# A change to a kernel

A Trainium2 kernel in raw Bass for eight cores. Each change is traced through the code before it is run; then its result is given, and at the end why.

## The inputs

From the reference program:

~~~python
kernel_name = 'mk_recurrent_d1_jaxref_4096_84cf19'
def setup_inputs(seed: int = 0):
    np.random.seed(seed)
    _w = jnp.asarray
    def _L0_attn_setup():
        import math
        import jax, jax.numpy as jnp
        import numpy as np
        NUM_HEADS = 32
        HIDDEN = 4096
        HEAD_DIM = HIDDEN // NUM_HEADS
        NEG_INF = -1e+30
        def _alibi_slopes(n: int) -> jnp.ndarray:
            cp2 = 2 ** math.floor(math.log2(n))
            base = 2.0 ** (-2.0 ** (-(math.log2(cp2) - 3)))
            slopes = base ** np.arange(1, cp2 + 1, dtype=np.float64)
            if cp2 != n:
                extra_base = 2.0 ** (-2.0 ** (-(math.log2(2 * cp2) - 3)))
                rem = min(cp2, n - cp2)
                extra = extra_base ** np.arange(1, 1 + 2 * rem, 2, dtype=np.float64)
                slopes = np.concatenate([slopes, extra])
            return jnp.asarray(slopes, dtype=jnp.float32)
        key = jax.random.key(seed)
        k1, k2, k3 = jax.random.split(key, 3)
        B, S = (2, 2048)
        hidden_states = jax.random.normal(k1, (B, S, HIDDEN), dtype=jnp.float32)
        Wqkv = jax.random.normal(k2, (HIDDEN, NUM_HEADS * HEAD_DIM + 2 * HEAD_DIM), dtype=jnp.float32) * 0.02
        Wo = jax.random.normal(k3, (HIDDEN, HIDDEN), dtype=jnp.float32) * 0.02
        return {'hidden_states': hidden_states, 'Wqkv': Wqkv, 'Wo': Wo}
    _L0_attn_in = _L0_attn_setup()
    def _L0_ffn_setup():
        import jax, jax.numpy as jnp
        import numpy as np
        HIDDEN = 4096
        INTER = 11008
        SPARSITY = 0.5
        def _ternary_weight(key, out_dim, in_dim, sparsity):
            k_mask, k_sign = jax.random.split(key)
            nonzero = jax.random.bernoulli(k_mask, 1.0 - sparsity, (out_dim, in_dim))
            sign = jnp.where(jax.random.bernoulli(k_sign, 0.5, (out_dim, in_dim)), 1.0, -1.0)
            return (nonzero * sign).astype(jnp.float32)
        key = jax.random.key(seed)
        kx, kg, ku, kd, ksg, ksu, ksd = jax.random.split(key, 7)
        x = jax.random.normal(kx, (4, 2048, HIDDEN), dtype=jnp.float32)
        Wg = _ternary_weight(kg, INTER, HIDDEN, SPARSITY)
        Wu = _ternary_weight(ku, INTER, HIDDEN, SPARSITY)
        Wd = _ternary_weight(kd, HIDDEN, INTER, SPARSITY)
        ag = jax.random.uniform(ksg, (INTER,), dtype=jnp.float32, minval=0.5, maxval=1.5) / np.sqrt(HIDDEN)
        au = jax.random.uniform(ksu, (INTER,), dtype=jnp.float32, minval=0.5, maxval=1.5) / np.sqrt(HIDDEN)
        ad = jax.random.uniform(ksd, (HIDDEN,), dtype=jnp.float32, minval=0.5, maxval=1.5) / np.sqrt(INTER)
        return {'x': x, 'Wg': Wg, 'Wu': Wu, 'Wd': Wd, 'ag': ag, 'au': au, 'ad': ad}
    _L0_ffn_in = _L0_ffn_setup()
    _d = {
        "L0_attn_hidden_states": _L0_attn_in["hidden_states"],
        "L0_attn_Wqkv": _L0_attn_in["Wqkv"],
        "L0_attn_Wo": _L0_attn_in["Wo"],
        "L0_ffn_Wg": _L0_ffn_in["Wg"],
        "L0_ffn_Wu": _L0_ffn_in["Wu"],
        "L0_ffn_Wd": _L0_ffn_in["Wd"],
        "L0_ffn_ag": _L0_ffn_in["ag"],
        "L0_ffn_au": _L0_ffn_in["au"],
        "L0_ffn_ad": _L0_ffn_in["ad"],
    }
    _x0 = _d["L0_attn_hidden_states"]
    _d["L0_attn_hidden_states"] = jax.random.normal(jax.random.fold_in(jax.random.key(seed), 1), (2, 4096, 4096), dtype=_x0.dtype)
    del _x0
    return _d
~~~

## The kernel

This version passes the check below. Parts that the changes do not touch are left out, as marked.

~~~python
import math
from contextlib import ExitStack
import numpy as np
import concourse.bass as bass
import concourse.mybir as mybir
from concourse.bass_utils import run_bass_kernel_spmd
F32 = mybir.dt.float32
BF16 = mybir.dt.bfloat16
AF = mybir.ActivationFunctionType
ALU = mybir.AluOpType
AX = mybir.AxisListType
B, S, HID, NH, DH, INTER = 2, 4096, 4096, 32, 128, 11008
HC = HID // 128
IC = INTER // 128
NBLK = S // 128
OWN = 32
TQ = NBLK * OWN
OTH = 128 - OWN
SCALE = 1.0 / math.sqrt(DH)
EPS = 1e-5
NEG = -1e30
NU = 2 * NH
SLOTS = 32
LAG = 4
RING = 4
TAIL = 5
def _alibi_slopes(n=NH):
    cp2 = 2 ** math.floor(math.log2(n))
    base = 2.0 ** (-(2.0 ** (-(math.log2(cp2) - 3))))
    slopes = base ** np.arange(1, cp2 + 1, dtype=np.float64)
    if cp2 != n:
        extra_base = 2.0 ** (-(2.0 ** (-(math.log2(2 * cp2) - 3))))
        rem = min(cp2, n - cp2)
        extra = extra_base ** np.arange(1, 1 + 2 * rem, 2, dtype=np.float64)
        slopes = np.concatenate([slopes, extra])
    return slopes.astype(np.float64)
SLOPES = _alibi_slopes()
NCH = (16, 32)
def width(half, c):
    return 512 - 32 * (c - 16 * half) if c >= 16 * half else 512
UOFF = ([], [])
UTOT = []
for _h in (0, 1):
    _o = 0
    for _c in range(NCH[_h]):
        UOFF[_h].append(_o)
        _o += width(_h, _c)
    UTOT.append(_o)
def cum(n):
    return 48 * (n // 2) + 16 * (n % 2)
def slot_chunk(n, t):
    if n < 0 or n >= NU:
        return None
    if n % 2 == 1:
        return t
    return t // 2 if t % 2 == 0 else None
M = {}
_c = 16512
def _put(name, nbytes):
    global _c
    M[name] = _c
    _c = (_c + nbytes + 31) // 32 * 32
_put("ones_bf", 256); _put("I_bf", 256); _put("idf", 512)
_put("ag_t", 344); _put("au_t", 344); _put("ad_t", 128)
_put("kpos", 128); _put("skp", 256); _put("mask", 128)
_put("bst", 384); _put("mv", 16); _put("varp", 8); _put("lcol", 8); _put("rstd", 8)
_put("mx", 16); _put("mhi", 8); _put("mlo", 8)
assert _c <= 19840, _c
M["xn"] = 19840
M["ktsb"] = 85376
M["vk"] = 93568
M["u0"] = 101760
M["u1"] = 119168
# ... lines 74 to 76 left out
M["rz"] = 181632
M["at"] = 183680
M["wring"] = 185728
M["sgs"] = 218496
M["hst"] = 222592
M["xtile"] = 101760
M["xntok"] = 134528
M["vT"] = 150912
M["wkv"] = 159104
M["xcv"] = 175488
assert M["xcv"] + 49152 <= 229344
M["atT"] = 101760
M["wo"] = 167296
M["sst"] = 183680
M["hA"] = 19840
M["hB"] = 191872
M["hC"] = 101760
# ... lines 94 to 96 left out
M["xE"] = 187776
assert M["xE"] + 4096 <= 191872 and M["hB"] + 18 * 2048 <= 229344
WDP = ((0, 22), (22, 44), (44, 65), (65, 86))
HLOADS = [("hA", 0, 10), ("hA", 10, 20), ("hA", 20, 30), ("hA", 30, 40),
          ("hB", 40, 49), ("hB", 49, 58),
          ("hC", 58, 67), ("hC", 67, 76), ("hC", 76, 86)]
S_BK = (4, 5)
PV_BK, RS_BK = 6, 7
def main_items():
    ffn = [(kind, ic) for ic in range(IC) for kind in ("g", "u")]
    items, done = [("q", 0)], 0
    total = len(ffn) + NH - 1 - TAIL
    for h in range(1, NH):
        upto = int(total * (2 * h - 1) / (NU + 1) - h) // 2 * 2
        items += ffn[done:upto] + [("q", h)]
        done = upto
    return items + ffn[done:]
ITEMS = main_items()
NPAIR = 32 * len(ITEMS)
def schedule():
    ev = [("ln", 0)]
    for i in range(32):
        if i + 1 < 32:
            ev.append(("ln", i + 1))
        ev.append(("nm", i))
        for g in range(8):
            ev.append(("tr", i, g))
        if i in (3, 7):
            ev.append(("kv", i // 4))
        if i >= 8 and (i - 8) % 3 == 2:
            ev.append(("kv", 2 + (i - 8) // 3))
    for q in range(8):
        ev.append(("vt", q))
    pos, released = 0, 0
    def main(upto):
        nonlocal pos
        if upto > pos:
            ev.append(("m", pos, upto))
            pos = upto
    def release():
        nonlocal released
        while released < pos // 32:
            ev.append(("rel", released))
            released += 1
    main(32)
    release()
    bound = 12
    total = NPAIR - 32 - 32 * TAIL
    for n in range(NU + 1):
        base = 32 + total * n // (NU + 1)
        share = 32 + total * (n + 1) // (NU + 1) - base - bound
        load = []
        for t in range(SLOTS):
            w = 300
            for m in (n - 1, n):
                c = slot_chunk(m, t)
                w += 0 if c is None else width(m % 2, c)
            load.append(w)
        acc = 0
        for t in range(SLOTS):
            ev.append(("pair", n, t))
            release()
            acc += load[t]
            main(base + share * acc // sum(load))
        main(base + share + 8)
        ev.append(("top", n))
        release()
        main(base + share + bound)
        ev.append(("spread", n))
    while pos < NPAIR:
        main(min(NPAIR, (pos // 32 + 1) * 32))
        release()
    return ev
def build_nc():
    nc = bass.Bass("TRN2", target_bir_lowering=False)
    def din(name, shape):
        return nc.dram_tensor(name, shape, F32, kind="ExternalInput").ap()
# ... lines 174 to 188 left out
    outT = nc.dram_tensor("outT", [HC, 128, TQ], F32, kind="ExternalOutput").ap()
    h_d = nc.dram_tensor("h_d", [IC, 128, TQ], BF16, kind="Internal").ap()
    at_d = nc.dram_tensor("at_d", [NH, 128, TQ], BF16, kind="Internal").ap()
    s_d = nc.dram_tensor("s_d", [HC, 128, TQ], F32, kind="Internal").ap()
    def sb(name, shape, dt, at=None, off=0):
        return nc.alloc_sbuf_tensor_at(name, shape, dt, offset=M[at or name] + off).ap()
    ones_bf = sb("ones_bf", [128, 128], BF16)
    I_bf = sb("I_bf", [128, 128], BF16)
# ... lines 197 to 203 left out
    bst = sb("bst", [128, 2, 48], F32)
    mv = sb("mv", [128, 2, 2], F32)
    varp = sb("varp", [128, 2, 1], F32)
    lcol = sb("lcol", [128, 2, 1], F32)
# ... lines 208 to 210 left out
    mlo = sb("mlo", [128, 4], BF16)
    xn = sb("xn", [128, HC, TQ], BF16)
    ktsb = sb("ktsb", [128, S], BF16)
    vk = sb("vk", [128, NBLK, 128], BF16)
    ub = [sb("u0", [128, UTOT[0]], F32), sb("u1", [128, UTOT[1]], F32)]
    pb = [sb("p0", [128, 2 * UTOT[0]], BF16, at="u0"),
          sb("p1", [128, 2 * UTOT[1]], BF16, at="u1")]
    acc = sb("acc", [128, 2, 512], F32)
    mb = sb("mb", [128, 2, 512], F32)
    qt = sb("qt", [128, 2, TQ], BF16)
    rz = sb("rz", [128, 512], F32)
    at = sb("at", [128, 2, 512], BF16)
    wring = sb("wring", [128, RING, HC, 128], BF16)
    sgs = sb("sgs", [128, 2, 512], F32)
    hst = sb("hst", [128, 2, TQ], BF16)
    xtile = sb("xtile", [128, 2, HID], F32)
    xntok = sb("xntok", [128, 2, HID], BF16)
    vT = sb("vT", [128, S], BF16)
    wkv = sb("wkv", [128, 2, HC, 128], BF16)
    xcv = [sb(f"xcv{i}", [128, HC, 384], BF16, at="xcv", off=i * 24576) for i in (0, 1)]
    atT = sb("atT", [128, NH, TQ], BF16)
    wo = sb("wo", [128, 2, HC, 128], BF16)
    sst = sb("sst", [128, 2, TQ], F32)
    hreg = {"hA": (sb("hA", [128, 40, TQ], BF16), 0),
            "hB": (sb("hB", [128, 18, TQ], BF16), 40),
            "hC": (sb("hC", [128, 28, TQ], BF16), 58)}
# ... lines 237 to 240 left out
    def hview(ic, half):
        reg = "hA" if ic < 40 else "hB" if ic < 58 else "hC"
        t, o = hreg[reg]
        return t[:, ic - o, 512 * half:512 * half + 512]
    ktv = ktsb.rearrange("d (j r) -> d j r", r=128)
    vTv = vT.rearrange("d (j r) -> d j r", r=128)
    P = nc.alloc_psum_tensor("P", [128, 8, 512], F32).ap()
    est = ExitStack()
    SM = {}
    names = ["c0", "c1", "c2", "c3", "c4", "c5", "c6", "c7", "ones",
             "x0", "x1", "bs", "mvs", "stat", "ln", "rstd", "xn", "trp", "trev", "wkv", "kv",
             "kve", "vtp", "vte",
             "qt", "skp", "s", "u", "mk", "ac", "acc", "tm", "mxr", "mh", "mx",
             "mbp", "mbe", "w", "p", "pv", "rs", "rz", "at", "atd0", "atd1",
             "w0", "w1", "w2", "w3", "fm", "sil", "h", "hd0", "hd1",
             "atl", "wo0", "wo1", "om", "oa", "ob", "sd0", "sd1",
             "wd0", "wd1", "wd2", "wd3", "ea", "dm", "gE", "gs", "o", "sl0", "sl1",
             "xl0", "xl1", "out0", "out1"]
    names += [f"hl{j}" for j in range(len(HLOADS))]
    for s_ in names:
        SM[s_] = est.enter_context(nc.semaphore("s_" + s_))
    sched = schedule()
    with nc.Block() as block:
        @block.sync
        def _(q):
            consts = ((idf, ident), (ag_t, agd), (au_t, aud), (ad_t, addv), (kpos, kposd),
                      (mask, maskd))
            for j, (dst, src) in enumerate(consts):
                q.dma_start(dst[:], src[:, :]).then_inc(SM[f"c{j}"], 16)
            for i in range(32):
                if i >= 2:
                    q.wait_ge(SM["xn"], i - 1)
                src = (x_own[i * 128:(i + 1) * 128, :] if i < 8
                       else x_oth[(i - 8) * 128:(i - 7) * 128, :])
                q.dma_start(xtile[:, i % 2, :], src).then_inc(SM[f"x{i % 2}"], 16)
            def at_store(m):
                q.wait_ge(SM["at"], m + 1)
                q.dma_start(at_d[m // 2, :, 512 * (m % 2):512 * (m % 2) + 512], at[:, m % 2, :]
                            ).then_inc(SM[f"atd{m % 2}"], 16)
                if m == NU - 1:
                    q.wait_ge(SM["atd0"], 16 * NH)
                    q.wait_ge(SM["atd1"], 16 * NH)
                    q.wait_ge(SM["pv"], cum(NU))
                    q.wait_ge(SM["rs"], NU)
                    for j in range(8):
                        q.dma_start(atT[:, 4 * j:4 * j + 4, :],
                                    at_d[4 * j:4 * j + 4, :, :].rearrange("h d t -> d h t")
                                    ).then_inc(SM["atl"], 16)
            def h_store(ic):
                q.wait_ge(SM["h"], ic + 1)
                q.dma_start(h_d[ic, :, :], hst[:, ic % 2, :]).then_inc(SM[f"hd{ic % 2}"], 16)
            for ev in sched:
                if ev[0] == "spread" and ev[1] >= 1:
                    at_store(ev[1] - 1)
                elif ev[0] == "rel" and ITEMS[ev[1]][0] == "u":
                    h_store(ITEMS[ev[1]][1])
            q.wait_ge(SM["hd0"], 16 * 43)
            q.wait_ge(SM["hd1"], 16 * 43)
            q.wait_ge(SM["fm"], len(ITEMS))
            for j, (reg, lo, hi) in enumerate(HLOADS[:6]):
                t, o = hreg[reg]
                q.dma_start(t[:, lo - o:hi - o, :],
                            h_d[lo:hi, :, :].rearrange("c p t -> p c t")
                            ).then_inc(SM[f"hl{j}"], 16)
            for oc in range(HC):
                q.wait_ge(SM["oa"], oc + 1)
                q.wait_ge(SM["ob"], oc + 1)
                q.dma_start(s_d[oc, :, :], sst[:, oc % 2, :]).then_inc(SM[f"sd{oc % 2}"], 16)
            for j, (reg, lo, hi) in enumerate(HLOADS):
                if j >= 6:
                    t, o = hreg[reg]
                    q.dma_start(t[:, lo - o:hi - o, :],
                                h_d[lo:hi, :, :].rearrange("c p t -> p c t")
                                ).then_inc(SM[f"hl{j}"], 16)
            q.wait_ge(SM["sd0"], 16 * 16)
# ... lines 316 to 329 left out
                                ).then_inc(SM[f"xl{half}"], 16)
            q.wait_ge(SM["out0"], 16 * HC)
            q.wait_ge(SM["out1"], 16 * HC)
        @block.gpsimd
        def _(g):
            g.dma_start(I_bf[:], ident[:, :]).then_inc(SM["c6"], 16)
            for f in range(2):
                g.dma_start(wkv[:, f, :, :], wkv4[f, :, :, :]).then_inc(SM["wkv"], 16)
            g.wait_ge(SM["vte"], 8)
            g.wait_ge(SM["kv"], 20)
            for k, (kind, idx) in enumerate(ITEMS):
                if k >= RING:
                    g.wait_ge(SM["fm"], k - RING + 1)
                src = {"q": wq4, "g": wg4, "u": wu4}[kind][idx, :, :, :]
                g.dma_start(wring[:, k % RING, :, :], src).then_inc(SM[f"w{k % RING}"], 16)
            g.wait_ge(SM["at"], NU)
            for oc in range(HC):
                if oc >= 2:
                    g.wait_ge(SM["om"], oc - 1)
                g.dma_start(wo[:, oc % 2, :, :], wo4[oc, :, :, :]
                            ).then_inc(SM[f"wo{oc % 2}"], 16)
            g.wait_ge(SM["om"], HC)
            for oc in range(HC):
                for pc, (lo, hi) in enumerate(WDP):
                    if oc >= 1:
                        g.wait_ge(SM["dm"], 4 * (oc - 1) + pc + 1)
                    g.dma_start(wd[:, pc, 0:hi - lo, :], wd4[oc, :, lo:hi, :]
                                ).then_inc(SM[f"wd{pc}"], 16)
        @block.tensor
        def _(t):
# ... lines 360 to 362 left out
            def tr(i, g):
                k = 8 * i + g
                t.wait_ge(SM["xn"], i + 1)
                if k >= 2:
                    t.wait_ge(SM["trev"], k - 1)
                for c in range(4):
                    cc = 4 * g + c
                    ins = t.matmul(P[:, S_BK[k % 2], c * 128:(c + 1) * 128],
                                   xntok[:, i % 2, cc * 128:(cc + 1) * 128], I_bf[:],
                                   start=True, stop=True)
                ins.then_inc(SM["trp"], 1)
            def kv(x):
                t.wait_ge(SM["wkv"], 32)
                t.wait_ge(SM["trev"], 32 * (x + 1) if x < 2 else 64 + 24 * (x - 1))
                if x >= 1:
                    t.wait_ge(SM["kve"], 2 * x)
                for f in range(2):
                    for cc in range(HC):
                        if x < 2:
                            out = P[:, (PV_BK, RS_BK)[f], :]
                            rhs = xn[:, cc, 512 * x:512 * x + 512]
                        else:
                            out = P[:, (PV_BK, RS_BK)[f], 0:384]
                            rhs = xcv[x % 2][:, cc, :]
                        ins = t.matmul(out, wkv[:, f, cc, :], rhs,
                                       start=(cc == 0), stop=(cc == HC - 1))
                    ins.then_inc(SM["kv"], 1)
            def vt(q):
                t.wait_ge(SM["kve"], 20)
                if q >= 2:
                    t.wait_ge(SM["vte"], q - 1)
                else:
                    t.wait_ge(SM["trev"], 256)
                for c in range(4):
                    j = 4 * q + c
                    ins = t.matmul(P[:, S_BK[q % 2], c * 128:(c + 1) * 128],
                                   vT[:, j * 128:(j + 1) * 128], I_bf[:], start=True, stop=True)
                ins.then_inc(SM["vtp"], 1)
            def main(lo, hi):
                for p in range(lo, hi):
                    k, cc = p // 32, p % 32
                    st = 2 * (k % 2)
                    if cc == 0:
                        t.wait_ge(SM[f"w{k % RING}"], 16 * (k // RING + 1))
                        if k >= 2:
                            kind, idx = ITEMS[k - 2]
                            t.wait_ge(SM[{"q": "qt", "g": "sil", "u": "h"}[kind]], idx + 1)
                    for half in range(2):
                        ins = t.matmul(P[:, st + half, :], wring[:, k % RING, cc, :],
                                       xn[:, cc, 512 * half:512 * half + 512],
                                       start=(cc == 0), stop=(cc == HC - 1))
                    if cc == HC - 1:
                        ins.then_inc(SM["fm"], 1)
            def score(n, c):
                h, half = n // 2, n % 2
                k = cum(n) + c
                N = width(half, c)
                if c == 0:
                    t.wait_ge(SM["qt"], h + 1)
                    if n == 0:
                        t.wait_ge(SM["vte"], 8)
                    else:
                        t.wait_ge(SM["mxr"], n)
                elif c == 1 and n >= 1:
                    t.wait_ge(SM["mbe"], n)
                if k >= 2:
                    t.wait_ge(SM["u"], k - 1)
                t.matmul(P[:, S_BK[k % 2], 0:N], ktsb[:, c * 128:(c + 1) * 128],
                         qt[:, h % 2, 512 * half + 512 - N:512 * half + 512],
                         start=True, stop=True).then_inc(SM["s"], 1)
            def weigh(n, c):
                half = n % 2
                k = cum(n) + c
                N = width(half, c)
                first, last_c = c == 0, c == NCH[half] - 1
                t.wait_ge(SM["p"], k + 1)
                if first and n >= 1:
                    t.wait_ge(SM["at"], n)
                pr = pb[half][:, 2 * UOFF[half][c]:2 * UOFF[half][c] + N]
                t.matmul(P[:, PV_BK, 512 - N:512], vk[:, c, :], pr, start=first, stop=last_c
                         ).then_inc(SM["pv"], 1)
            def row_sums(n):
                half = n % 2
                if n >= 1:
                    t.wait_ge(SM["rz"], n)
                for c in range(NCH[half]):
                    N = width(half, c)
                    o = 2 * UOFF[half][c]
                    ins = t.matmul(P[:, RS_BK, 512 - N:512], ones_bf[:], pb[half][:, o:o + N],
                                   start=(c == 0), stop=(c == NCH[half] - 1))
                ins.then_inc(SM["rs"], 1)
            def top(n):
                t.wait_ge(SM["acc"], n + 1)
                t.wait_ge(SM["u"], cum(n + 1))
                for b in range(4):
                    ins = t.transpose(P[:, S_BK[0], b * 128:(b + 1) * 128],
                                      acc[:, n % 2, b * 128:(b + 1) * 128], idf[:])
                ins.then_inc(SM["tm"], 1)
            def spread(n):
                t.wait_ge(SM["mx"], n + 1)
                for b in range(4):
                    o = P[:, S_BK[1], b * 128:(b + 1) * 128]
                    t.matmul(o, mhi[:, b:b + 1].to_broadcast([128, 128]), I_bf[:],
                             start=True, stop=False)
                    ins = t.matmul(o, mlo[:, b:b + 1].to_broadcast([128, 128]), I_bf[:],
                                   start=False, stop=True)
                ins.then_inc(SM["mbp"], 1)
            def pair(n, s_):
                c = slot_chunk(n, s_)
                if c is not None:
                    score(n, c)
                if n >= 1 and s_ >= LAG:
                    c = slot_chunk(n - 1, s_ - LAG)
                    if c is not None:
                        weigh(n - 1, c)
            def flush(n):
                for s_ in range(SLOTS - LAG, SLOTS):
                    c = slot_chunk(n, s_)
                    if c is not None:
                        weigh(n, c)
            for ev in sched:
                if ev[0] == "tr":
                    tr(ev[1], ev[2])
                elif ev[0] == "kv":
                    kv(ev[1])
                elif ev[0] == "vt":
                    vt(ev[1])
                elif ev[0] == "m":
                    main(ev[1], ev[2])
                elif ev[0] == "pair":
                    pair(ev[1], ev[2])
                elif ev[0] == "top":
                    if ev[1] < NU:
                        top(ev[1])
                    if ev[1] >= 1:
                        flush(ev[1] - 1)
                        row_sums(ev[1] - 1)
                elif ev[0] == "spread" and ev[1] < NU:
                    spread(ev[1])
            t.wait_ge(SM["atl"], 16 * 8)
            t.wait_ge(SM["h"], IC)
            t.wait_ge(SM["sil"], IC)
            for oc in range(HC):
                t.wait_ge(SM[f"wo{oc % 2}"], 16 * (oc // 2 + 1))
                if oc >= 4:
                    t.wait_ge(SM["oa"], oc - 3)
                    t.wait_ge(SM["ob"], oc - 3)
                for cc in range(NH):
                    for half in range(2):
                        ins = t.matmul(P[:, (2 * oc + half) % 8, :], wo[:, oc % 2, cc, :],
                                       atT[:, cc, 512 * half:512 * half + 512],
                                       start=(cc == 0), stop=(cc == NH - 1))
                ins.then_inc(SM["om"], 1)
            t.wait_ge(SM["oa"], HC)
            t.wait_ge(SM["ob"], HC)
            first_ic = {lo: j for j, (_, lo, _) in enumerate(HLOADS)}
            for oc in range(HC):
                if oc >= 4:
                    t.wait_ge(SM["gE"], 2 * oc - 6)
                for pc, (lo, hi) in enumerate(WDP):
                    t.wait_ge(SM[f"wd{pc}"], 16 * (oc + 1))
                    for ic in range(lo, hi):
                        if oc == 0 and ic in first_ic:
                            t.wait_ge(SM[f"hl{first_ic[ic]}"], 16)
                        for half in range(2):
                            ins = t.matmul(P[:, 2 * (oc % 4) + half, :], wd[:, pc, ic - lo, :],
                                           hview(ic, half), start=(ic == 0), stop=(ic == IC - 1))
                            if ic == IC - 1 and half == 0:
                                ins.then_inc(SM["ea"], 1)
                    ins.then_inc(SM["dm"], 1)
        @block.vector
        def _(v):
# ... lines 535 to 538 left out
            nac = [0]
            def ln(i):
                v.wait_ge(SM[f"x{i % 2}"], 16 * (i // 2 + 1))
                for j in range(8):
                    ins = v.bn_stats(bst[:, i % 2, j * 6:(j + 1) * 6],
                                     xtile[:, i % 2, j * 512:(j + 1) * 512])
                ins.then_inc(SM["bs"], 1)
                v.wait_ge(SM["bs"], i + 1)
                v.bn_aggr(mv[:, i % 2, :], bst[:, i % 2, :]).then_inc(SM["mvs"], 1)
                v.wait_ge(SM["mvs"], i + 1)
                v.tensor_scalar_add(varp[:, i % 2, :], mv[:, i % 2, 1:2], EPS
                                    ).then_inc(SM["stat"], 1)
            def nm(i):
                v.wait_ge(SM["rstd"], i + 1)
                if i >= 2:
                    v.wait_ge(SM["trp"], 8 * (i - 1))
                v.tensor_scalar(xntok[:, i % 2, :], xtile[:, i % 2, :], mv[:, i % 2, 0:1],
                                rstd[:, i % 2, 0:1], ALU.subtract, ALU.mult
                                ).then_inc(SM["xn"], 1)
            def head_bias(h):
                v.tensor_scalar(skp[:, h % 2, :], kpos[:], float(SLOPES[h]), None, ALU.mult
                                ).then_inc(SM["skp"], 1)
            def shift(n, c):
                half = n % 2
                N = width(half, c)
                o = UOFF[half][c]
                if c == 0:
                    v.wait_ge(SM["mbe"], n + 1)
                    v.wait_ge(SM["ac"], cum(n + 1))
                v.tensor_tensor(ub[half][:, o:o + N], ub[half][:, o:o + N],
                                mb[:, n % 2, 512 - N:512], ALU.subtract).then_inc(SM["w"], 1)
            def greatest(n, c):
                half = n % 2
                N = width(half, c)
                o = UOFF[half][c]
                v.wait_ge(SM["u"], cum(n) + c + 1)
                if c >= 16 * half:
                    v.tensor_tensor(ub[half][:, o:o + OWN], ub[half][:, o:o + OWN], mask[:],
                                    ALU.add).then_inc(SM["mk"], 1)
                    nmk[0] += 1
# ... lines 579 to 583 left out
                else:
                    v.wait_ge(SM["ac"], nac[0])
                    ins = v.tensor_tensor(acc[:, n % 2, 512 - N:512],
                                          acc[:, n % 2, 512 - N:512], ub[half][:, o:o + N],
                                          ALU.max)
                ins.then_inc(SM["ac"], 1)
                nac[0] += 1
                if c == NCH[half] - 1:
                    v.wait_ge(SM["ac"], nac[0])
                    v.nop().then_inc(SM["acc"], 1)
            def pair(n, s_):
                if n < NU and s_ == 0 and n % 2 == 0 and n // 2 + 1 < NH:
                    head_bias(n // 2 + 1)
                if n >= 1:
                    c = slot_chunk(n - 1, s_)
                    if c is not None:
                        shift(n - 1, c)
                c = slot_chunk(n, s_)
                if c is not None:
                    greatest(n, c)
            def top(n):
                v.wait_ge(SM["tm"], n + 1)
                if n >= 1:
                    v.wait_ge(SM["mbp"], n)
                v.tensor_reduce(mx[:], P[:, S_BK[0], :].rearrange("p (b k) -> p b k", k=128),
                                AX.X, ALU.max).then_inc(SM["mxr"], 1)
                v.wait_ge(SM["mxr"], n + 1)
                v.tensor_copy(mhi[:], mx[:]).then_inc(SM["mh"], 1)
                v.wait_ge(SM["mh"], n + 1)
                v.tensor_tensor(mlo[:], mx[:], mhi[:], ALU.subtract).then_inc(SM["mx"], 1)
            def norm(m):
                v.wait_ge(SM["rs"], m + 1)
                v.reciprocal(rz[:], P[:, RS_BK, :]).then_inc(SM["rz"], 1)
                v.wait_ge(SM["rz"], m + 1)
                v.wait_ge(SM["pv"], cum(m + 1))
                if m >= 2:
                    v.wait_ge(SM[f"atd{m % 2}"], 16 * (m // 2))
                v.tensor_tensor(at[:, m % 2, :], P[:, PV_BK, :], rz[:], ALU.mult
                                ).then_inc(SM["at"], 1)
            def ffn(k, ic):
                st = 2 * (k % 2)
                v.wait_ge(SM["fm"], k + 1)
                v.wait_ge(SM["sil"], ic + 1)
                if ic >= 2:
                    v.wait_ge(SM[f"hd{ic % 2}"], 16 * (ic // 2))
                v.scalar_tensor_tensor(hst[:, ic % 2, :].rearrange("p (b k) -> p b k", k=512),
                                       P[:, st:st + 2, :], au_t[:, ic:ic + 1],
                                       sgs[:, :, :], ALU.mult, ALU.mult
                                       ).then_inc(SM["h"], 1)
# ... lines 633 to 665 left out
        def _(s):
            s.wait_ge(SM["c1"], 16)
            s.wait_ge(SM["c3"], 16)
            def ln(i):
                s.wait_ge(SM["stat"], i + 1)
                s.activation(lcol[:, i % 2, :], varp[:, i % 2, :], AF.Ln).then_inc(SM["ln"], 1)
                s.wait_ge(SM["ln"], i + 1)
                if i >= 2:
                    s.wait_ge(SM["xn"], i - 1)
                s.activation(rstd[:, i % 2, :], lcol[:, i % 2, :], AF.Exp, scale=-0.5
                             ).then_inc(SM["rstd"], 1)
            def tr(i, g):
                k = 8 * i + g
                s.wait_ge(SM["trp"], k + 1)
                if i < 8:
                    dst = xn[:, 4 * g:4 * g + 4, i * 128:(i + 1) * 128]
                else:
                    x, j = (i - 8) // 3, (i - 8) % 3
                    if x >= 2 and j == 0 and g == 0:
                        s.wait_ge(SM["kv"], 2 * (x + 1))
                    dst = xcv[x % 2][:, 4 * g:4 * g + 4, j * 128:(j + 1) * 128]
                s.activation(dst, P[:, S_BK[k % 2], :].rearrange("p (c t) -> p c t", t=128),
                             AF.Copy).then_inc(SM["trev"], 1)
            def kv(x):
                for f, dst in ((0, ktv), (1, vTv)):
                    s.wait_ge(SM["kv"], 2 * x + f + 1)
                    bk = (PV_BK, RS_BK)[f]
                    if x < 2:
                        d = dst[:, 16 * x:16 * x + 16, 0:OWN]
                        src = P[:, bk, :].rearrange("d (j r) -> d j r", r=OWN)
                    else:
                        d = dst[:, 4 * (x - 2):4 * (x - 2) + 4, OWN:128]
                        src = P[:, bk, 0:384].rearrange("d (j r) -> d j r", r=OTH)
                    s.activation(d, src, AF.Copy).then_inc(SM["kve"], 1)
            def vt(q):
                s.wait_ge(SM["vtp"], q + 1)
                s.activation(vk[:, 4 * q:4 * q + 4, :],
                             P[:, S_BK[q % 2], :].rearrange("p (c d) -> p c d", d=128),
                             AF.Copy).then_inc(SM["vte"], 1)
            def qt_out(k, h):
                s.wait_ge(SM["fm"], k + 1)
                if h >= 2:
                    s.wait_ge(SM["s"], 48 * (h - 1))
                s.activation(qt[:, h % 2, :].rearrange("p (b k) -> p b k", k=512),
                             P[:, 2 * (k % 2):2 * (k % 2) + 2, :], AF.Copy,
                             scale=SCALE).then_inc(SM["qt"], 1)
            def biased(n, c):
                h, half = n // 2, n % 2
                k = cum(n) + c
                N = width(half, c)
# ... lines 716 to 719 left out
                if n >= 2:
                    s.wait_ge(SM["pv"], cum(n - 2) + c + 1)
                    if c == 0:
                        s.wait_ge(SM["rs"], n - 1)
                s.activation(ub[half][:, o:o + N], P[:, S_BK[k % 2], 0:N], AF.Identity,
                             bias=skp[:, h % 2, c:c + 1]).then_inc(SM["u"], 1)
            def expo(n, c):
                half = n % 2
                N = width(half, c)
                o = UOFF[half][c]
                s.wait_ge(SM["w"], cum(n) + c + 1)
                s.activation(pb[half][:, 2 * o:2 * o + N], ub[half][:, o:o + N], AF.Exp
                             ).then_inc(SM["p"], 1)
            def pair(n, s_):
                c = slot_chunk(n, s_)
                if c is not None:
                    biased(n, c)
                if n >= 1:
                    c = slot_chunk(n - 1, s_)
                    if c is not None:
                        expo(n - 1, c)
            def spread(n):
                s.wait_ge(SM["mbp"], n + 1)
                s.activation(mb[:, n % 2, :], P[:, S_BK[1], :], AF.Copy).then_inc(SM["mbe"], 1)
            def ffn(k, ic):
                st = 2 * (k % 2)
                s.wait_ge(SM["fm"], k + 1)
                if ic >= 1:
                    s.wait_ge(SM["h"], ic)
                s.activation(sgs[:, :, :], P[:, st:st + 2, :], AF.Silu,
                             scale=ag_t[:, ic:ic + 1]).then_inc(SM["sil"], 1)
            for ev in sched:
                if ev[0] == "ln":
                    ln(ev[1])
                elif ev[0] == "tr":
                    tr(ev[1], ev[2])
                elif ev[0] == "kv":
                    kv(ev[1])
                elif ev[0] == "vt":
                    vt(ev[1])
                elif ev[0] == "pair":
                    pair(ev[1], ev[2])
                elif ev[0] == "spread" and ev[1] < NU:
                    spread(ev[1])
                elif ev[0] == "rel" and ITEMS[ev[1]][0] == "q":
                    qt_out(ev[1], ITEMS[ev[1]][1])
                elif ev[0] == "rel" and ITEMS[ev[1]][0] == "g":
                    ffn(ev[1], ITEMS[ev[1]][1])
            for oc in range(HC):
                s.wait_ge(SM["om"], oc + 1)
                if oc >= 2:
                    s.wait_ge(SM[f"sd{oc % 2}"], 16 * (oc // 2))
                s.activation(sst[:, oc % 2, 0:512], P[:, (2 * oc) % 8, :], AF.Copy
                             ).then_inc(SM["oa"], 1)
            for e in range(2 * HC):
                oc, half = e // 2, e % 2
                if half == 0:
                    s.wait_ge(SM["ea"], oc + 1)
                else:
                    s.wait_ge(SM["dm"], 4 * oc + 4)
                if e >= 1:
# ... lines 781 to 788 left out
def _rows(c):
    b, p = c // 4, c % 4
    blk = 128 * np.arange(NBLK)[:, None]
    own = blk + OWN * p + np.arange(OWN)[None, :]
    rest = np.concatenate([np.arange(OWN * p), np.arange(OWN * (p + 1), 128)])
    return b, own.reshape(-1), (blk + rest[None, :]).reshape(-1)
# ... lines 795 to 801 left out
    def lay(a):
        return np.ascontiguousarray(a)
# ... lines 804 to 830 left out
def _unstage(c, oT):
    b, own, _ = _rows(c)
    return oT.reshape(HID, TQ).T, b, own
def kernel(**inputs):
    in_maps = _stage(inputs)
    nc = build_nc()
    res = run_bass_kernel_spmd(nc, in_maps, core_ids=list(range(8)))
    y = np.empty((B, S, HID), np.float32)
    for c in range(8):
        rows, b, own = _unstage(c, res.results[c]["outT"])
        y[b, own] = rows
    return y
~~~

## The check

Each version is built for the chip and then run in the instruction-level simulator with its race detector on. The run must end, and the outputs must be finite and agree with the reference within bounds. A version can fail by a data race, a semaphore race, a deadlock, NaN or inf, wrong values, a read of memory that it has not written, or a refusal by the build. The simulator fills memory that was never written with NaN and refuses most reads of bytes that still belong to an earlier tile.

## Change 1, to the kernel above

~~~diff
--- before.py
+++ after.py
@@ -24,6 +24,8 @@
 LAG = 4
 RING = 4
 TAIL = 5
+FIRST = 18
+LNM = 22
 def _alibi_slopes(n=NH):
     cp2 = 2 ** math.floor(math.log2(n))
     base = 2.0 ** (-(2.0 ** (-(math.log2(cp2) - 3))))
@@ -81,10 +83,10 @@
 M["hst"] = 222592
 M["xtile"] = 101760
 M["xntok"] = 134528
-M["vT"] = 150912
-M["wkv"] = 159104
-M["xcv"] = 175488
-assert M["xcv"] + 49152 <= 229344
+M["vT"] = 142720
+M["wkv"] = 150912
+M["xcv"] = 167296
+assert M["xcv"] + 16384 <= M["at"]
 M["atT"] = 101760
 M["wo"] = 167296
 M["sst"] = 183680
@@ -104,30 +106,33 @@
 PV_BK, RS_BK = 6, 7
 def main_items():
     ffn = [(kind, ic) for ic in range(IC) for kind in ("g", "u")]
-    items, done = [("q", 0)], 0
-    total = len(ffn) + NH - 1 - TAIL
+    items, done = ffn[:FIRST] + [("q", 0)], FIRST
+    start = 32 * (FIRST + 1)
+    total = 32 * (len(ffn) + NH - TAIL) - start
     for h in range(1, NH):
-        upto = int(total * (2 * h - 1) / (NU + 1) - h) // 2 * 2
+        at = start + total * (2 * h - 1) // (NU + 1)
+        upto = (at // 32 - 1 - h) // 2 * 2
         items += ffn[done:upto] + [("q", h)]
         done = upto
     return items + ffn[done:]
 ITEMS = main_items()
 NPAIR = 32 * len(ITEMS)
+def other_runs(x):
+    runs, o = [], 256 * x
+    while o < 256 * (x + 1):
+        blk, r = o // OTH, o % OTH
+        n = min(OTH - r, 256 * (x + 1) - o)
+        whole = (256 * (x + 1) - o) // OTH
+        if r == 0 and whole > 1:
+            runs.append((o - 256 * x, whole * OTH, blk, 0, whole))
+            o += whole * OTH
+        else:
+            runs.append((o - 256 * x, n, blk, r, 1))
+            o += n
+    return runs
 def schedule():
     ev = [("ln", 0)]
-    for i in range(32):
-        if i + 1 < 32:
-            ev.append(("ln", i + 1))
-        ev.append(("nm", i))
-        for g in range(8):
-            ev.append(("tr", i, g))
-        if i in (3, 7):
-            ev.append(("kv", i // 4))
-        if i >= 8 and (i - 8) % 3 == 2:
-            ev.append(("kv", 2 + (i - 8) // 3))
-    for q in range(8):
-        ev.append(("vt", q))
-    pos, released = 0, 0
+    pos, released = 64, 0
     def main(upto):
         nonlocal pos
         if upto > pos:
@@ -138,13 +143,35 @@
         while released < pos // 32:
             ev.append(("rel", released))
             released += 1
-    main(32)
+    for i in range(8):
+        if i + 1 < 8:
+            ev.append(("ln", i + 1))
+        ev.append(("nm", i))
+        if i >= 4:
+            ev.append(("mh", (i - 4) // 2, 0, 16 * (i % 2), 16 * (i % 2) + 16))
+        for g in range(8):
+            ev.append(("tr", i, g))
+        if i in (3, 7):
+            ev.append(("kv", i // 4))
+    ev.append(("mh", 0, 1, 0, 32))
+    ev.append(("mh", 1, 1, 0, 32))
+    for i in range(8, 32):
+        ev.append(("ln", i))
+        ev.append(("nm", i))
+        ev.append(("tt", i))
+        release()
+        main(pos + LNM)
+        if i % 2 == 1:
+            ev.append(("kv", 2 + (i - 8) // 2))
+    ev.append(("vt",))
+    main(32 * (FIRST + 1))
     release()
     bound = 12
-    total = NPAIR - 32 - 32 * TAIL
+    start = pos
+    total = NPAIR - start - 32 * TAIL
     for n in range(NU + 1):
-        base = 32 + total * n // (NU + 1)
-        share = 32 + total * (n + 1) // (NU + 1) - base - bound
+        base = start + total * n // (NU + 1)
+        share = start + total * (n + 1) // (NU + 1) - base - bound
         load = []
         for t in range(SLOTS):
             w = 300
@@ -224,10 +251,10 @@
     sgs = sb("sgs", [128, 2, 512], F32)
     hst = sb("hst", [128, 2, TQ], BF16)
     xtile = sb("xtile", [128, 2, HID], F32)
-    xntok = sb("xntok", [128, 2, HID], BF16)
+    xntok = sb("xntok", [128, HID], BF16)
     vT = sb("vT", [128, S], BF16)
     wkv = sb("wkv", [128, 2, HC, 128], BF16)
-    xcv = [sb(f"xcv{i}", [128, HC, 384], BF16, at="xcv", off=i * 24576) for i in (0, 1)]
+    xcv = sb("xcv", [128, HC, 256], BF16)
     atT = sb("atT", [128, NH, TQ], BF16)
     wo = sb("wo", [128, 2, HC, 128], BF16)
     sst = sb("sst", [128, 2, TQ], F32)
@@ -249,7 +276,7 @@
     SM = {}
     names = ["c0", "c1", "c2", "c3", "c4", "c5", "c6", "c7", "ones",
              "x0", "x1", "bs", "mvs", "stat", "ln", "rstd", "xn", "trp", "trev", "wkv", "kv",
-             "kve", "vtp", "vte",
+             "kve", "tt", "vtt",
              "qt", "skp", "s", "u", "mk", "ac", "acc", "tm", "mxr", "mh", "mx",
              "mbp", "mbe", "w", "p", "pv", "rs", "rz", "at", "atd0", "atd1",
              "w0", "w1", "w2", "w3", "fm", "sil", "h", "hd0", "hd1",
@@ -267,7 +294,7 @@
                       (mask, maskd))
             for j, (dst, src) in enumerate(consts):
                 q.dma_start(dst[:], src[:, :]).then_inc(SM[f"c{j}"], 16)
-            for i in range(32):
+            def x_load(i):
                 if i >= 2:
                     q.wait_ge(SM["xn"], i - 1)
                 src = (x_own[i * 128:(i + 1) * 128, :] if i < 8
@@ -289,8 +316,12 @@
             def h_store(ic):
                 q.wait_ge(SM["h"], ic + 1)
                 q.dma_start(h_d[ic, :, :], hst[:, ic % 2, :]).then_inc(SM[f"hd{ic % 2}"], 16)
+            x_load(0)
+            x_load(1)
             for ev in sched:
-                if ev[0] == "spread" and ev[1] >= 1:
+                if ev[0] == "nm" and ev[1] + 2 < 32:
+                    x_load(ev[1] + 2)
+                elif ev[0] == "spread" and ev[1] >= 1:
                     at_store(ev[1] - 1)
                 elif ev[0] == "rel" and ITEMS[ev[1]][0] == "u":
                     h_store(ITEMS[ev[1]][1])
@@ -333,10 +364,9 @@
         @block.gpsimd
         def _(g):
             g.dma_start(I_bf[:], ident[:, :]).then_inc(SM["c6"], 16)
+            g.wait_ge(SM["x1"], 16)
             for f in range(2):
                 g.dma_start(wkv[:, f, :, :], wkv4[f, :, :, :]).then_inc(SM["wkv"], 16)
-            g.wait_ge(SM["vte"], 8)
-            g.wait_ge(SM["kv"], 20)
             for k, (kind, idx) in enumerate(ITEMS):
                 if k >= RING:
                     g.wait_ge(SM["fm"], k - RING + 1)
@@ -368,12 +398,15 @@
                 for c in range(4):
                     cc = 4 * g + c
                     ins = t.matmul(P[:, S_BK[k % 2], c * 128:(c + 1) * 128],
-                                   xntok[:, i % 2, cc * 128:(cc + 1) * 128], I_bf[:],
+                                   xntok[:, cc * 128:(cc + 1) * 128], I_bf[:],
                                    start=True, stop=True)
                 ins.then_inc(SM["trp"], 1)
             def kv(x):
                 t.wait_ge(SM["wkv"], 32)
-                t.wait_ge(SM["trev"], 32 * (x + 1) if x < 2 else 64 + 24 * (x - 1))
+                if x < 2:
+                    t.wait_ge(SM["trev"], 32 * (x + 1))
+                else:
+                    t.wait_ge(SM["tt"], 16 * 2 * (x - 1))
                 if x >= 1:
                     t.wait_ge(SM["kve"], 2 * x)
                 for f in range(2):
@@ -382,22 +415,21 @@
                             out = P[:, (PV_BK, RS_BK)[f], :]
                             rhs = xn[:, cc, 512 * x:512 * x + 512]
                         else:
-                            out = P[:, (PV_BK, RS_BK)[f], 0:384]
-                            rhs = xcv[x % 2][:, cc, :]
+                            out = P[:, (PV_BK, RS_BK)[f], 0:256]
+                            rhs = xcv[:, cc, :]
                         ins = t.matmul(out, wkv[:, f, cc, :], rhs,
                                        start=(cc == 0), stop=(cc == HC - 1))
                     ins.then_inc(SM["kv"], 1)
-            def vt(q):
-                t.wait_ge(SM["kve"], 20)
-                if q >= 2:
-                    t.wait_ge(SM["vte"], q - 1)
-                else:
-                    t.wait_ge(SM["trev"], 256)
-                for c in range(4):
-                    j = 4 * q + c
-                    ins = t.matmul(P[:, S_BK[q % 2], c * 128:(c + 1) * 128],
-                                   vT[:, j * 128:(j + 1) * 128], I_bf[:], start=True, stop=True)
-                ins.then_inc(SM["vtp"], 1)
+            def main_half(k, half, lo, hi):
+                if lo == 0:
+                    t.wait_ge(SM[f"w{k % RING}"], 16)
+                    t.wait_ge(SM["trev"], 32 * (half + 1))
+                for cc in range(lo, hi):
+                    ins = t.matmul(P[:, 2 * k + half, :], wring[:, k, cc, :],
+                                   xn[:, cc, 512 * half:512 * half + 512],
+                                   start=(cc == 0), stop=(cc == HC - 1))
+                if half == 1 and hi == HC:
+                    ins.then_inc(SM["fm"], 1)
             def main(lo, hi):
                 for p in range(lo, hi):
                     k, cc = p // 32, p % 32
@@ -420,7 +452,7 @@
                 if c == 0:
                     t.wait_ge(SM["qt"], h + 1)
                     if n == 0:
-                        t.wait_ge(SM["vte"], 8)
+                        t.wait_ge(SM["vtt"], 16)
                     else:
                         t.wait_ge(SM["mxr"], n)
                 elif c == 1 and n >= 1:
@@ -485,8 +517,8 @@
                     tr(ev[1], ev[2])
                 elif ev[0] == "kv":
                     kv(ev[1])
-                elif ev[0] == "vt":
-                    vt(ev[1])
+                elif ev[0] == "mh":
+                    main_half(*ev[1:])
                 elif ev[0] == "m":
                     main(ev[1], ev[2])
                 elif ev[0] == "pair":
@@ -550,9 +582,11 @@
                                     ).then_inc(SM["stat"], 1)
             def nm(i):
                 v.wait_ge(SM["rstd"], i + 1)
-                if i >= 2:
-                    v.wait_ge(SM["trp"], 8 * (i - 1))
-                v.tensor_scalar(xntok[:, i % 2, :], xtile[:, i % 2, :], mv[:, i % 2, 0:1],
+                if 1 <= i <= 8:
+                    v.wait_ge(SM["trp"], 8 * i)
+                elif i > 8:
+                    v.wait_ge(SM["tt"], 16 * (i - 8))
+                v.tensor_scalar(xntok[:], xtile[:, i % 2, :], mv[:, i % 2, 0:1],
                                 rstd[:, i % 2, 0:1], ALU.subtract, ALU.mult
                                 ).then_inc(SM["xn"], 1)
             def head_bias(h):
@@ -677,15 +711,16 @@
             def tr(i, g):
                 k = 8 * i + g
                 s.wait_ge(SM["trp"], k + 1)
-                if i < 8:
-                    dst = xn[:, 4 * g:4 * g + 4, i * 128:(i + 1) * 128]
-                else:
-                    x, j = (i - 8) // 3, (i - 8) % 3
-                    if x >= 2 and j == 0 and g == 0:
-                        s.wait_ge(SM["kv"], 2 * (x + 1))
-                    dst = xcv[x % 2][:, 4 * g:4 * g + 4, j * 128:(j + 1) * 128]
-                s.activation(dst, P[:, S_BK[k % 2], :].rearrange("p (c t) -> p c t", t=128),
+                s.activation(xn[:, 4 * g:4 * g + 4, i * 128:(i + 1) * 128],
+                             P[:, S_BK[k % 2], :].rearrange("p (c t) -> p c t", t=128),
                              AF.Copy).then_inc(SM["trev"], 1)
+            def tt(i):
+                x = (i - 8) // 2
+                s.wait_ge(SM["xn"], i + 1)
+                if x >= 1:
+                    s.wait_ge(SM["kv"], 2 * (x + 2))
+                s.dma_start_transpose(xcv[:, :, 128 * (i % 2):128 * (i % 2) + 128], xntok[:]
+                                      ).then_inc(SM["tt"], 16)
             def kv(x):
                 for f, dst in ((0, ktv), (1, vTv)):
                     s.wait_ge(SM["kv"], 2 * x + f + 1)
@@ -693,15 +728,16 @@
                     if x < 2:
                         d = dst[:, 16 * x:16 * x + 16, 0:OWN]
                         src = P[:, bk, :].rearrange("d (j r) -> d j r", r=OWN)
+                        ins = s.activation(d, src, AF.Copy)
                     else:
-                        d = dst[:, 4 * (x - 2):4 * (x - 2) + 4, OWN:128]
-                        src = P[:, bk, 0:384].rearrange("d (j r) -> d j r", r=OTH)
-                    s.activation(d, src, AF.Copy).then_inc(SM["kve"], 1)
-            def vt(q):
-                s.wait_ge(SM["vtp"], q + 1)
-                s.activation(vk[:, 4 * q:4 * q + 4, :],
-                             P[:, S_BK[q % 2], :].rearrange("p (c d) -> p c d", d=128),
-                             AF.Copy).then_inc(SM["vte"], 1)
+                        for first, n, blk, r, nb in other_runs(x - 2):
+                            d = dst[:, blk:blk + nb, OWN + r:OWN + r + n // nb]
+                            src = P[:, bk, first:first + n].rearrange("d (j r) -> d j r", j=nb)
+                            ins = s.activation(d, src, AF.Copy)
+                    ins.then_inc(SM["kve"], 1)
+            def vt():
+                s.wait_ge(SM["kve"], 28)
+                s.dma_start_transpose(vk[:], vT[:]).then_inc(SM["vtt"], 16)
             def qt_out(k, h):
                 s.wait_ge(SM["fm"], k + 1)
                 if h >= 2:
@@ -755,8 +791,10 @@
                     tr(ev[1], ev[2])
                 elif ev[0] == "kv":
                     kv(ev[1])
+                elif ev[0] == "tt":
+                    tt(ev[1])
                 elif ev[0] == "vt":
-                    vt(ev[1])
+                    vt()
                 elif ev[0] == "pair":
                     pair(ev[1], ev[2])
                 elif ev[0] == "spread" and ev[1] < NU:
~~~

### Trace

1. The hunks in order.
- Constants FIRST=18 and LNM=22. The map moves vT, wkv and xcv down; a new assert ends xcv at M["at"].
- main_items puts 18 ffn items before q0. other_runs is new. schedule interleaves own blocks with "mh" events, and other blocks with "tt" and main.
- xntok has one slot; xcv is one [128,32,256] tile. Semaphores vtp and vte go; tt and vtt come.
- sync: x_load is driven by nm events. gpsimd: the wkv load waits on x1; the waits on vte and kv before wring go.
- tensor: kv waits on tt, vt goes, main_half arrives, score waits on vtt.
- vector: nm has new waits. scalar: tt and vt are transposing DMAs; kv evacuates by runs.

2. Bytes. xtile 101760+32768=134528; xntok +8192=142720; vT +8192=150912; wkv +16384=167296; xcv +16384=183680, exactly M["at"], so the assert holds. wring spans 185728 to 218496, sgs ends at 222592, and hst starts there. The prefix buffers no longer touch wring, sgs or hst, so dropping the waits `g.wait_ge(SM["vte"], 8)` and `g.wait_ge(SM["kv"], 20)` exposes no overlap.

3. xcv does overlap attention buffers that lie below 183680: u1 (119168 plus 12544*4 ends at 169344), rz at 181632, and acc, mb and qt between them, whose lines are left out. Could qt_out for q0 overwrite xcv while kv(13) reads it? The loop ends with pos = 64+24*22 = 592; item 18 ends at 608, emitted after kv(13). qt_out waits fm>=19, and the skill's TensorE page states that matmuls complete in program order. Closed. u0 and u1 are first written after score(0,0), which waits vtt 16; that follows kve 28, hence every xtile, xntok, vT, wkv and xcv reader.

4. The single xntok. nm(1) waits trp 8, nm(8) waits trp 64, nm(9) waits tt 16, nm(31) waits tt 368 = 23 transposes (blocks 8 to 30). Each is the full set of readers of the previous block. The transposing DMA waits xn >= i+1 before reading. No two tt transfers are in flight together: tt(9) needs xn 10, which needs tt 16. So counting on one shared semaphore is sound, although the skill's DMA page warns about partial counts.

5. xcv reuse. tt(10): x=1 waits kv 6, meaning kv(0), kv(1) and kv(2), two increments each. tt(30): x=11 waits kv 26, meaning through kv(12). kv(2) waits tt 32; kv(13) waits 16*2*12=384, all 24. Columns alternate 0 and 128. Correct.

6. Transpose hazards. That page warns of silent corruption between two transposing streams. Only scalar issues them; gpsimd issues casts, sync plain copies. vt waits kve 28 (14 kv calls, two each), after tt(31) landed. Data is bf16, 128 partitions, and the starts 134528, 142720, 167296 and 93568 are multiples of 32. Wanted: xcv[p,c,t] = xntok[t,128c+p], and vk[p,c,d] = vT[d,128c+p]; both calls use the same shape, [128,32,128] from [128,4096]. The Trainium skill does not say how this builder call orders a three-dimensional output; the natural blocking gives just this layout.

7. other_runs. x=0: (0,192,0,0,2), (192,64,2,0,1). x=1: (0,32,2,64,1), (32,192,3,0,2), (224,32,5,0,1). x=2: (0,64,5,32,1), (64,192,6,0,2). The pattern repeats every 768 tokens; 12 calls cover 3072 = 32*96. Views: d is [128,2,96] at columns 32:128 for nb=2, and src splits 192 as j=2. For (0,32,2,64,1), columns 96:128 complete block 2. Only the last activation increments kve; the skill's PSUM page calls the ScalarE queue strict FIFO, and the increment follows the last activation on it. kv(x) waits kve 2x before rewriting banks 6 and 7.

8. main_half. Event i=4: k=0, cc 0..15; i=5: 16..31 into bank 0; i=6 and 7: bank 2. Then half 1 into banks 1 and 3, raising fm to 1 and 2. Half 0 waits trev 32 (blocks 0..3), half 1 trev 64. Meanwhile tr writes xn columns from 512 up and uses banks 4 and 5, kv banks 6 and 7. No start flag lands in an open bank. The waits on w0 and w1 at 16 come at lo==0.

9. Can the interleave deadlock? At i=8: scalar tt(8), then rel 0 (g0, waits fm 1), and vector rel 1 (u0, waits sil 1). PE main 64..86 opens k=2, waiting sil 1. At i=9, 86..108 opens k=3, waiting h 1. At i=10, rel 2 precedes main 108..130, whose k=4 needs sil 2. In general item k opens 32 pairs after item k-2 ended; calls advance 22 with a release before each, so that release always comes earlier. Scalar tt(10) waits for kv(2), which needs only tt 32 and kve 4, both earlier in its queue. A sync h_store waits on h from work whose x_load was already issued: nm(8) issues x_load(10) before the store for u0. gpsimd waits x1 16, given by x_load(1) at the start. No cycle.

10. LayerNorm order. ln(8) to ln(31) are emitted once each, ln(0) before the first loop and ln(1) to ln(7) in it. x_load(i) waits xn i-1, so xtile slot i%2 is free. nm events start at 0, and x_load(31) is issued at nm(29).

11. Item placement. NPAIR=32*204=6528; total = 6528-608-160 = 5760 in both functions. h=1: at=696, upto=(21-1-1)//2*2=18, so q1 is item 19, ending at 640 <= 696. h=31: at=6013, upto=154, q31 is item 185, ending at 5952. Each q(h) ends at most 64 pairs before the base of round 2h-1; a round is about 88 pairs, so it lies in round 2h-2 or at its end. qt_out waits s>=48(h-1), the scores through n=2h-3, already issued. FIRST and upto are even, so g and u stay adjacent around sgs.

12. Banks at the attention start: score(0,0) reuses bank 4 after trev 64 was awaited in kv(1); PV and RS banks are free after kve 28, reached through vtt. ktsb is complete by the same wait. Vector's startup waits for au_t, and the opening lines of biased, are left out; the diff changes neither.

13. Weighing: no race, cycle or uncovered read was found. The riskiest access is the transposing DMA into xcv and vk, closed for order by `t.wait_ge(SM["tt"], 16 * 2 * (x - 1))` and `t.wait_ge(SM["vtt"], 16)`; its accepted shape is the remaining doubt, with a refusal or wrong values as the alternatives. The forecast is a pass.

Verdict before the run: it passes the check (chance of passing: 79 in 100).

### Result

The version passed the check.

## Why change 1 passed

A near version deadlocked:

~~~text
DeadlockException: Deadlock detected!
simulate(): machine quiescent with 5 timeline(s) still parked — deadlock:
  Core 0: SP waits for DVE, DVE waits for SP.
  Core 0: SP is stuck at I-131 (EventSemaphore, just before kernel.py:302): s_xn (Sem116) is 15 and must be >= 16. DVE I-33457 (TensorScalarPtr, kernel.py:585) would add 1, but comes 17 instructions after I-33440, where DVE is stuck; 16 more instructions would add to it.
  Core 0: DVE is stuck at I-33440 (EventSemaphore, just before kernel.py:659): s_hd0 (Sem152) is 0 and must be >= 16. SP I-162 (DMACopy, kernel.py:318) would add 16, but comes 31 instructions after I-131, where SP is stuck; 42 more instructions would add to it.
[cut]
~~~

From that version to this one:

~~~diff
--- before.py
+++ after.py
@@ -295,5 +295,5 @@
             for j, (dst, src) in enumerate(consts):
                 q.dma_start(dst[:], src[:, :]).then_inc(SM[f"c{j}"], 16)
-            for i in range(32):
+            def x_load(i):
                 if i >= 2:
                     q.wait_ge(SM["xn"], i - 1)
@@ -317,6 +317,10 @@
                 q.wait_ge(SM["h"], ic + 1)
                 q.dma_start(h_d[ic, :, :], hst[:, ic % 2, :]).then_inc(SM[f"hd{ic % 2}"], 16)
+            x_load(0)
+            x_load(1)
             for ev in sched:
-                if ev[0] == "spread" and ev[1] >= 1:
+                if ev[0] == "nm" and ev[1] + 2 < 32:
+                    x_load(ev[1] + 2)
+                elif ev[0] == "spread" and ev[1] >= 1:
                     at_store(ev[1] - 1)
                 elif ev[0] == "rel" and ITEMS[ev[1]][0] == "u":
~~~

The case turns on the SP queue running in order, as the code and message show. Its x loads wait on `xn`, which DVE raises. DVE's `ffn` for ic=2 waits `hd0` >= 16, which only `h_store(0)` on SP can raise. The change puts FFN items between the remaining blocks, so the two chains now interleave.

The near version put all 32 x loads first in the SP queue. SP parked at the load for i=17 (`xn` is 15, needs 16). DVE had finished `nm(14)` and stood at `v.wait_ge(SM[f"hd{ic % 2}"], 16 * (ic // 2))`, value 16, ahead of `nm(15)`. The store that would add 16, I-162, lies 31 instructions after I-131: fifteen loads with their waits, then the store's wait and copy. Neither side could move.

Here `if ev[0] == "nm" and ev[1] + 2 < 32:` walks the loads in schedule order. `x_load(10)` goes out at `nm(8)`. The release that follows holds item 1, so `h_store(0)` is queued before `x_load(11)`, long before DVE reaches ic=2. In the kernel before the change, every load was also first in the queue, but no FFN item ran before the last block, so no `nm` stood behind an `hd` wait.

On a chip. No chip run of this version is shown, and a pass in the simulator leaves that open.

The trace in hindsight. The forecast was right. Step 9 decided it, with step 10 placing the loads. It checked that an `h_store` waits only on work whose load is out, but never traced the opposite wait, DVE on `hd0` at ic=2, which is what the near version hung on.

One detail of step 9 is false: kv(2) "needs only tt 32 and kve 4, both earlier in its queue". It also waits `wkv` 32, already met at kv(0).

Step 6 guessed the output order of the three-dimensional transpose; the pass settles the accepted shape, and that order in the simulator only. Step 3 rests on left-out map lines and the unseen opening of `biased`; step 12 names its left-out lines.

To carry over. When new work is interleaved into an engine's stream, check each in-order DMA queue that serves both the old and the new work: trace both directions, what its queued loads wait for and which engine waits for the stores queued behind them.
